# A change to a kernel

A Trainium2 kernel in Tile for eight cores. Each change is traced through the code before it is run; then its result is given, and at the end why.

## The inputs

From the reference program:

~~~python
kernel_name = 'mk_prb_d2_jaxref_r4_7aa8d6'
~~~

The reference program's inputs, by name, type and shape, before any split over the cores:

~~~text
L0_attn_x: bfloat16 [2, 2048, 256]
L0_attn_w_qkv: bfloat16 [256, 768]
L0_attn_w_out: bfloat16 [256, 256]
L0_ffn_w1: bfloat16 [1024, 256]
L0_ffn_b1: bfloat16 [1024]
L0_ffn_w2: bfloat16 [256, 1024]
L0_ffn_b2: bfloat16 [256]
L1_attn_time_mix_k: bfloat16 [256]
L1_attn_time_mix_v: bfloat16 [256]
L1_attn_time_mix_r: bfloat16 [256]
L1_attn_W_k: bfloat16 [256, 256]
L1_attn_W_v: bfloat16 [256, 256]
L1_attn_W_r: bfloat16 [256, 256]
L1_attn_W_o: bfloat16 [256, 256]
L1_attn_time_decay: bfloat16 [256]
L1_attn_time_first: bfloat16 [256]
L1_ffn_router: bfloat16 [256, 8]
L1_ffn_experts_gate: bfloat16 [8, 256, 128]
L1_ffn_experts_up: bfloat16 [8, 256, 128]
L1_ffn_experts_down: bfloat16 [8, 128, 256]
L1_ffn_shared_gate: bfloat16 [256, 256]
L1_ffn_shared_up: bfloat16 [256, 256]
L1_ffn_shared_down: bfloat16 [256, 256]
~~~

## The kernel

This version passes the check below. Parts that the changes do not touch are left out, as marked.

~~~python
import numpy as np
import ml_dtypes
import concourse.bass as bass
import concourse.tile as tile
from concourse import mybir
F32 = mybir.dt.float32
BF = mybir.dt.bfloat16
I32 = mybir.dt.int32
ALU = mybir.AluOpType
ACTF = mybir.ActivationFunctionType
P = 128
NCH = 4
CH = 512
BLK = 128
HB = BLK + 1
SL = 130
GROUPS = [list(range(8))]
NEG = -1.0e30
ONES = float(np.array([1.0, 1.0], ml_dtypes.bfloat16).view(np.float32)[0])
def input_shard_spec():
    return {"L0_attn_x": ("core_a", None, None)}
def _tables():
    T, D = 2048, 16
    inv = 1.0 / (10000.0 ** (np.arange(0, D, 2, dtype=np.float32) / np.float32(D)))
    fr = np.outer(np.arange(T, dtype=np.float32), inv.astype(np.float32)).astype(np.float32)
    cos, sin = np.cos(fr).T, np.sin(fr).T
    c16 = np.repeat(cos, 2, axis=0)
    s16 = np.repeat(sin, 2, axis=0).copy()
    s16[0::2] *= -1.0
    tq = np.tile(np.concatenate([c16, s16], 0), (4, 1))
    tc_ = np.tile(c16, (8, 1))
    ts_ = np.tile(s16, (8, 1))
    return [np.ascontiguousarray(a).astype(ml_dtypes.bfloat16) for a in (tq, tc_, ts_)]
class CountedPE:
    def __init__(self, eng):
        self.eng, self.cols = eng, 0.0
    def matmul(self, out, lhsT, rhs, **kw):
        part = lhsT.partition_size() / 128.0 if out.partition_size() > 32 else 0.25
        self.cols += part * out.free_size()
        return self.eng.matmul(out, lhsT=lhsT, rhs=rhs, **kw)
    def transpose(self, out, src, ident):
        self.cols += out.free_size()
        return self.eng.transpose(out, src, ident)
def kernel(tc, ins, outs):
    nc = tc.nc
    out = outs[0]
    V, S, G, SY = nc.vector, nc.scalar, nc.gpsimd, nc.sync
    PE = CountedPE(nc.tensor)
# ... lines 49 to 62 left out
    with ctx:
        cp = ctx.enter_context(tc.sbuf_pool(name="const", bufs=1))
        wk = ctx.enter_context(tc.sbuf_pool(name="work", bufs=2))
# ... lines 66 to 69 left out
        def mm_tile():
            return ps_mm.tile([P, 512], F32, name="mm")
        def tr_tile():
            t = ps_mm.tile([P, 1024], BF, name="trp", tag="mm")
            return t
        ET = mybir.EngineType
        ctx.enter_context(tc.manual_schedule(engines={ET.PE, ET.Activation, ET.DVE, ET.Pool, ET.SP}))
        def after(inst, dep):
            tc.add_manual_dep(inst.ins if hasattr(inst, "ins") else inst, (dep.ins if hasattr(dep, "ins") else dep).name,
                              mybir.DependencyInfo(mybir.DependencyClass.Sync, mybir.DependencyReason.DATA), reason="order")
        xo = cp.tile([P, 4, 256], BF, name="xo")
        for c in range(4):
            (SY if c == 0 else G).dma_start(out=xo[:, c, :], in_=x[bass.ds(j * BLK + CH * c, BLK), :])
        cst = cp.tile([P, 3 * P], BF, name="cst")
        SY.dma_start(out=cst[:], in_=cst_d[:, :])
        ident, causal, onesm = cst[:, 0:P], cst[:, P:2 * P], cst[:, 2 * P:3 * P]
        wqkv = ins["L0_attn_w_qkv"]
        wraw = cp.tile([P, 2, 3, 64], BF, name="wraw")
        for s in range(3):
            S.dma_start(out=wraw[:, :, s, :], in_=wqkv.rearrange("(k p) c -> p k c", p=P)[:, :, bass.ds(j * 64 + 256 * s, 64)])
        tq = cp.tile([P, 2048], BF, name="tq")
        tcos = cp.tile([P, 2048], BF, name="tcos")
        tsin = cp.tile([P, 2048], BF, name="tsin")
        def rope_load(c):
            for d, t in ((tq_d, tq), (tc_d, tcos), (ts_d, tsin)):
                SY.dma_start(out=t[:, CH * c:CH * (c + 1)], in_=d[:, CH * c:CH * (c + 1)])
        rope_load(0)
        w1n = cp.tile([P, 8, 256], BF, name="w1n")
        def mid_loads(dep):
            after(SY.dma_start(out=w1n[:], in_=ins["L0_ffn_w1"].rearrange("(n p) d -> p n d", p=P)), dep)
            rope_load(1)
        w2n = cp.tile([P, 2, 1024], BF, name="w2n")
        xh = cp.tile([4, 256], BF, name="xh")
        hm = cp.tile([P, 4], F32, name="hm")
        vecb = cp.tile([P, 24], BF, name="vecb")
        vec = cp.tile([P, 24], F32, name="vec")
        wn = cp.tile([P, 4, 2, 256], BF, name="wn")
        wout = cp.tile([P, 4, 256], BF, name="wout")
        gate = cp.tile([P, 2, 8, P], BF, name="gate")
        up = cp.tile([P, 2, 8, P], BF, name="up")
        down = cp.tile([P, 8, 256], BF, name="down")
        sgu = cp.tile([P, 2, 2, 256], BF, name="sgu")
        sdown = cp.tile([P, 2, 256], BF, name="sdown")
        rout = cp.tile([P, 2, 8], BF, name="rout")
        rout32 = cp.tile([P, 2, 8], F32, name="rout32")
        b1, b2 = vec[:, 0:8], vec[:, 8:10]
        mixv = [vec[:, 10 + 2 * i:12 + 2 * i] for i in range(3)]
        wdec, ufirst = vec[:, 16:18], vec[:, 18:20]
        def mid2_loads(dep):
            after(SY.dma_start(out=w2n[:], in_=ins["L0_ffn_w2"].rearrange("(n p) d -> p n d", p=P)), dep)
            SY.dma_start(out=vecb[:, 0:8], in_=ins["L0_ffn_b1"].rearrange("(n p) -> p n", p=P))
            for i, n in enumerate(("L0_ffn_b2", "L1_attn_time_mix_k", "L1_attn_time_mix_v", "L1_attn_time_mix_r",
                                   "L1_attn_time_decay", "L1_attn_time_first")):
                SY.dma_start(out=vecb[:, 8 + 2 * i:10 + 2 * i], in_=ins[n].rearrange("(n p) -> p n", p=P))
            for i, n in enumerate(("W_k", "W_v", "W_r", "W_o")):
                SY.dma_start(out=wn[:, i, :, :], in_=ins["L1_attn_" + n].rearrange("(n p) d -> p n d", p=P))
            SY.dma_start(out=xh[0:1, :], in_=x[bass.ds((j * BLK + 2047) % 2048, 1), :])
            for c in range(1, 4):
                SY.dma_start(out=xh[c:c + 1, :], in_=x[bass.ds(j * BLK + (CH * c - 1), 1), :])
            for hh in range(4):
                SY.dma_start(out=wout[32 * hh:32 * hh + 16, :, :],
                             in_=ins["L0_attn_w_out"].rearrange("(g r) c -> r g c", r=64)[16 * hh:16 * hh + 16, :, :])
            rope_load(2)
        def late_loads(dep):
            after(SY.dma_start(out=hm[:], in_=hm_d[bass.ds(pid, 1), :, :].rearrange("a p f -> (a p) f")), dep)
            SY.dma_start(out=rout[:], in_=ins["L1_ffn_router"].rearrange("(k p) e -> p k e", p=P))
            for t, n in ((gate, "experts_gate"), (up, "experts_up")):
                for k in range(2):
                    SY.dma_start(out=t[:, k, :, :], in_=ins["L1_ffn_" + n][:, k * P:(k + 1) * P, :].rearrange("e p d -> p e d"))
            SY.dma_start(out=down[:], in_=ins["L1_ffn_experts_down"].rearrange("e p d -> p e d"))
            for i, n in enumerate(("shared_gate", "shared_up")):
                SY.dma_start(out=sgu[:, i, :, :], in_=ins["L1_ffn_" + n].rearrange("(k p) d -> p k d", p=P))
            SY.dma_start(out=sdown[:], in_=ins["L1_ffn_shared_down"].rearrange("(k p) d -> p k d", p=P))
            rope_load(3)
        def rsqrt(vin, shape, pool, nm):
            y = pool.tile(shape, F32, name=nm + "y")
            V.tensor_scalar(y[:], vin, 1e-5, None, op0=ALU.add)
            G.tensor_tensor(y[:], y[:], neg_half[:], op=ALU.pow)
            return y
        wqk = cp.tile([P, 2, 3, 4, 32], BF, name="wqk")
        def wqk_prep():
            for k in range(2):
                q4 = wraw[:, k, 0, :].rearrange("p (h d) -> p h d", d=16)
                k4 = wraw[:, k, 1, :].rearrange("p (h d) -> p h d", d=16)
                for dst, lo, src, sw in ((0, 0, q4, 0), (0, 16, q4, 1), (1, 0, k4, 0), (1, 16, k4, 0), (2, 0, k4, 1), (2, 16, k4, 1)):
                    o = wqk[:, k, dst, :, lo:lo + 16]
                    if sw:
                        G.tensor_copy(o[:, :, 0:16:2], src[:, :, 1:16:2])
                        V.tensor_copy(o[:, :, 1:16:2], src[:, :, 0:16:2])
                    else:
                        (V if lo == 0 else G).tensor_copy(o, src)
        qT = cp.tile([P, 2048], BF, name="qT")
        kTz = [cp.tile([P, 2048], BF, name=f"kT{i}") for i in range(2)]
        half_mask = cp.tile([P, 2], F32, name="half_mask")
        head_ones = cp.tile([P, 4], BF, name="head_ones")
        head_mask = cp.tile([P, 4], F32, name="head_mask")
        nrm = cp.tile([P, 4], F32, name="nrm")
        obuf = cp.tile([P, 4 * CH], BF, name="obuf")
        vv = cp.tile([P, 16, 4, 32], BF, name="vv")
        xs = [cp.tile([P, 2, P], BF, name=f"xs{c}") for c in range(4)]
        xg = [cp.tile([P, 8, 2, P], BF, name=f"xg{c}") for c in range(4)]
        xlast = cp.tile([P, 40, 2], BF, name="xlast")
        eps = cp.tile([P, 1], F32, name="eps")
        V.memset(eps[:], 1e-5)
        neg_half = cp.tile([P, 2], F32, name="neg_half")
        V.memset(neg_half[:], -0.5)
        def ownln(c0, c1, between=None):
            n_ = c1 - c0
            st = wk.tile([P, n_, 6], F32, name=f"st{c0}", bufs=1)
            mv = wk.tile([P, n_, 2], F32, name=f"mv{c0}", bufs=1)
            for n in range(n_):
                V.bn_stats(st[:, n, :], xo[:, c0 + n, :])
            for n in range(n_):
                V.bn_aggr(mv[:, n, :], st[:, n, :])
            rs = wk.tile([P, n_], F32, name=f"rs{c0}", bufs=1)
            S.activation(rs[:], mv[:, :, 1], ACTF.Sqrt, bias=eps[:])
            if between is not None:
                between()
            V.reciprocal(rs[:], rs[:])
            xn = wk.tile([P, n_, 256], BF, name=f"xn{c0}", bufs=1)
            for n in range(n_):
                V.tensor_scalar(xn[:, n, :], xo[:, c0 + n, :], mv[:, n, 0:1], rs[:, n:n + 1], op0=ALU.subtract, op1=ALU.mult)
            for n in range(n_):
                tp = tr_tile()
                for m in range(2):
                    PE.transpose(tp[:, m * P:(m + 1) * P], xn[:, n, m * P:(m + 1) * P], ident)
                last = S.copy(xs[c0 + n][:], tp[:, 0:256].rearrange("p (m t) -> p m t", m=2))
            return last
        def xgather(c):
            with tc.collective(replica_groups=GROUPS, shared_outs=[xg[c][:]], sems=1) as cc:
                (sem,) = cc.sems
                inc = cc.remote_dma_broadcast_einops(xg[c][:], xs[c][:], remote_sem=sem, repeat="R p k t -> S p R k t")
                cc.wait_inc(sem, inc, acquire=[xg[c][:]])
        def xlast_copy(c):
            return G.tensor_copy(xlast[:, 8 + 8 * c:16 + 8 * c, :], xg[c][:, :, :, P - 1])
        def prep(c):
            tcols = slice(CH * c, CH * (c + 1))
            def xr(k):
                return xg[c][:, bass.ds(grp * 4, 4), k, :]
            def proj(w):
                pt = mm_tile()
                for k in range(2):
                    PE.matmul(pt[:], lhsT=wqk[:, k, w, :, :].rearrange("p h d -> p (h d)"), rhs=xr(k), start=(k == 0), stop=(k == 1))
                return pt
            V.tensor_tensor(qT[:, tcols], proj(0)[:], tq[:, tcols], op=ALU.mult)
            yield 1
            ka = wk.tile([P, CH], BF, name="ka", bufs=1)
            V.tensor_tensor(ka[:], proj(1)[:], tcos[:, tcols], op=ALU.mult)
            yield 1
            kb = wk.tile([P, CH], BF, name="kb", bufs=1)
# ... lines 220 to 231 left out
            sqq = wk.tile([P, 2, CH], BF, name="sqq")
            E = V if c == 1 else G
# ... lines 234 to 237 left out
            for i in range(2):
                for n in range(4):
                    PE.matmul(pv[:, 16 * i + 4 * n:16 * i + 4 * n + 4], lhsT=sqq[:, i, n * P:(n + 1) * P], rhs=head_ones[:],
                              start=True, stop=True, skip_group_check=True)
            V.tensor_reduce(nrm[:, c:c + 1], pv[:, 0:32], axis=mybir.AxisListType.X, op=ALU.max)
            yield 1
        osend = [cp.tile([P, 8, SL], BF, name=f"osend{i}") for i in range(2)]
        ohalo = cp.tile([P, 1], BF, name="ohalo")
        V.memset(ohalo[:], 0.0)
        recvs = [cp.tile([P, 8, SL], BF, name=f"recv{i}") for i in range(3)]
        pvts = {}
        def qk(c, kb, hp):
# ... lines 250 to 252 left out
            sc = ps_s.tile([P, 2, 512], F32, name="sc")
            for h2 in range(2):
                rows = slice(64 * h2, 64 * h2 + 64)
                PE.matmul(sc[:, h2, 0:n], lhsT=kTz[hp][rows, kb * P:(kb + 1) * P],
                          rhs=qT[rows, CH * c + qs:CH * (c + 1)], start=True, stop=(r < 0), skip_group_check=True)
            if r >= 0:
                for h2 in range(2):
                    PE.matmul(sc[:, h2, 0:P], lhsT=ident, rhs=causal, start=False, stop=True, skip_group_check=True)
            pr = pp.tile([P, 2, 512], BF, name="pr")
            S.activation(pr[:, :, 0:n], sc[:, :, 0:n], ACTF.Exp, scale=0.25)
            return pr
        def pv_mm(c, kb, prs):
            r = kb - 4 * c
            qs = 128 * r if r > 0 else 0
            n = 512 - qs
            if kb == 0:
                pvts[c] = ps_pv.tile([P, 512], F32, name="pvt")
            pvt = pvts[c]
            for hp in range(2):
                for h2 in range(2):
                    h = hp + 2 * h2
                    PE.matmul(pvt[32 * h:32 * h + 32, qs:512], lhsT=vv[:, kb, h, :], rhs=prs[hp][:, h2, 0:n],
                              start=(kb == 0), stop=(kb == 4 * c + 3), skip_group_check=True)
        safe = {}
        def normalise(pvt, dst):
            ot = wk.tile([P, 16, 32], F32, name="ot", bufs=1)
            V.transpose(ot[:].rearrange("p b r -> p (b r)"), pvt[:])
            rc = wk.tile([P, 16], F32, name="rc")
            V.reciprocal(rc[:], ot[:, :, 16])
            yield 1
            V.tensor_tensor(on[:, :, 0:16], ot[:, :, 0:16], rc[:].unsqueeze(2).to_broadcast([P, 16, 16]), op=ALU.mult)
            V.transpose(dst, on[:].rearrange("p b r -> p (b r)"))
        def norm(c):
# ... lines 286 to 293 left out
            E = S.copy if c == 3 else V.tensor_copy
# ... lines 295 to 304 left out
        def guard_flag(pair):
            ind = wk.tile([P, 1], BF, name="ind")
            mx = wk.tile([P, 1], F32, name="gmx")
            V.tensor_reduce(mx[:], nrm[:, 0:2 * pair + 2], axis=mybir.AxisListType.X, op=ALU.max)
            V.tensor_scalar(ind[:], mx[:], 240.0, None, op0=ALU.is_gt)
            yield
            pt = mm_tile()
            PE.matmul(pt[0:1, 0:1], lhsT=ind[:], rhs=head_sum[:], start=True, stop=True)
            fl = wk.tile([1, 1], I32, name="fl")
            V.tensor_scalar(fl[:], pt[0:1, 0:1], 1.0, None, op0=ALU.min)
            safe[pair] = fl
        def safe_attention(pair):
# ... lines 317 to 321 left out
            po = ps_pv.tile([P, 512], F32, name="pvt") if pair else mm_tile()
            with tc.For_i(0, 8) as i:
                g = i + 8 * pair
                def scores(kb, diag):
                    for h in range(4):
                        PE.matmul(t[:, h * P:(h + 1) * P], lhsT=qm[:, h, :], rhs=kTz[h % 2][:, blk(kb)],
                                  start=True, stop=not diag, skip_group_check=True)
                        if diag:
                            PE.matmul(t[:, h * P:(h + 1) * P], lhsT=causal, rhs=ident, start=False, stop=True, skip_group_check=True)
                    return t[:].rearrange("p (h k) -> p h k", h=4)
                for h in range(4):
                    V.tensor_scalar(qm[:, h, :], qT[:, blk(g)], head_mask[:, h:h + 1], None, op0=ALU.mult)
                m = wk.tile([P, 4], F32, name="rowmax")
                V.tensor_reduce(m[:], scores(g, True), axis=mybir.AxisListType.X, op=ALU.max)
                with tc.For_i(0, g) as kb:
                    m2 = wk.tile([P, 4], F32, name="rowmax2")
                    V.tensor_reduce(m2[:], scores(kb, False), axis=mybir.AxisListType.X, op=ALU.max)
                    V.tensor_tensor(m[:], m[:], m2[:], op=ALU.max)
                V.tensor_scalar(m[:], m[:], -0.25, None, op0=ALU.mult)
                PE.matmul(po[:, 0:P], lhsT=wz[:, 0:P], rhs=wz[:, 0:P], start=True, stop=False, skip_group_check=True)
                def block(kb, diag):
                    sc = scores(kb, diag)
# ... lines 344 to 351 left out
                    for h in range(4):
                        PE.matmul(po[32 * h:32 * h + 32, 0:P], lhsT=vb[:, h, :], rhs=prT[:, h, :],
                                  start=False, stop=diag, skip_group_check=True)
                with tc.For_i(0, g) as kb:
                    block(kb, False)
                block(g, True)
                ot = prT[:, 9:11, :].rearrange("p a t -> p (a t)").bitcast(F32).rearrange("p (b r) -> p b r", r=32)
                rc = prT[:, 11, :].bitcast(F32)[:, 0:4]
                V.transpose(ot.rearrange("p b r -> p (b r)"), po[:, 0:P])
                V.reciprocal(rc, ot[:, :, 16])
                V.tensor_tensor(on[:, 0:4, 0:16], ot[:, :, 0:16], rc.unsqueeze(2).to_broadcast([P, 4, 16]), op=ALU.mult)
                V.transpose(obuf[:, bass.ds(i * P + CH, P)], on[:, 0:4, :].rearrange("p b r -> p (b r)"))
        def guard(pair):
            safe[pair] = nc.values_load(safe[pair][0:1, 0:1], engines=[ET.PE, ET.Activation, ET.DVE, ET.Pool, ET.SP], min_val=0, max_val=1)
            with tc.If(safe[pair] > 0, preferred_fallthrough_block=True):
                safe_attention(pair)
        w1T = cp.tile([P, 2, 1024], BF, name="w1T")
        w2T = cp.tile([P, 8, 256], BF, name="w2T")
        hg = wk.tile([P, 8, 2, 2 * HB], BF, name="hg", bufs=1)
        al1 = cp.tile([P, 8], F32, name="al1")
        wAB = cp.tile([P, 3, 2, 2, 256], BF, name="wAB")
        woT = cp.tile([P, 2, 256], BF, name="woT")
        woc = cp.tile([P, 4, 256], BF, name="woc")
        fb = cp.tile([P, 2, 4, HB], F32, name="fb")
        fbc = cp.tile([P, 2, 4, HB], F32, name="fbc")
        wdec_rep = cp.tile([P, 2, P], F32, name="wdec_rep")
        w128 = cp.tile([P, 2, 4], F32, name="w128")
        wcum = cp.tile([P, 2, P], F32, name="wcum")
        uwc = cp.tile([P, 8], F32, name="uwc")
        on = cp.tile([P, 16, 32], BF, name="on")
        tree = fbc[:].rearrange("p n c t -> p (n c t)")
        sg2 = fb[:].rearrange("p n c t -> p (n c t)").bitcast(BF)[:, 0:2048].rearrange("p (n d) -> p n d", n=2)
        al2 = cp.tile([P, 2], F32, name="al2")
        om = cp.tile([P, 6], F32, name="om")
        rsum = cp.tile([P, 4], F32, name="rsum")
        fbb = cp.tile([P, 2, 4, HB], BF, name="fbb")
# ... lines 388 to 402 left out
        def memsets2():
            dep = G.memset(zz[:], 0.0)
            G.memset(pcar[:], NEG)
            G.memset(qcar[:], 0.0)
            for i in range(2):
                G.memset(qls[i][:, :, 0:1], 0.0)
                G.memset(qas[i][:, :, 0:1], 1.0)
            return dep
        sg1 = hg[:].rearrange("p m h t -> p (m h t)")[:, 0:2048].rearrange("p (n d) -> p n d", n=8)
        def abs_mean(dst, w, sign, n, size):
            G.tensor_tensor(w[:], w[:], sign, op=ALU.mult)
            yield 1
            half = size // 2
            t = tree[:, 0:n * half].rearrange("p (n d) -> p n d", n=n)
            G.tensor_tensor(t, w[:, :, 0:half], w[:, :, half:size], op=ALU.add)
            yield 1
            while half > 1:
                half //= 2
                G.tensor_tensor(t[:, :, 0:half], t[:, :, 0:half], t[:, :, half:2 * half], op=ALU.add)
            G.tensor_scalar(dst[:].unsqueeze(2), t[:, :, 0:1], 1.0 / size, None, op0=ALU.mult)
# ... lines 423 to 463 left out
        ident32 = cp.tile([P, P], F32, name="ident32")
        def consts2():
            G.tensor_copy(ident32[:], ident)
            G.tensor_copy(rout32[:], rout[:])
            G.tensor_scalar(sdown[:], sdown[:], 0.5, None, op0=ALU.mult)
        def consts():
            G.tensor_copy(vec[:, 0:20], vecb[:, 0:20])
            for m in range(2):
                G.tensor_scalar(wdec_rep[:, m, :], zz[:], wdec[:, m:m + 1], None, op0=ALU.add)
            G.tensor_scalar(w128[:], wdec_rep[:, :, 0:4], 128.0, None, op0=ALU.mult)
            uw = wk.tile([P, 2], F32, name="uw", bufs=1)
            G.tensor_tensor(uw[:], wdec, ufirst, op=ALU.add)
            G.tensor_scalar(uwc[:, 0:2], uw[:], 30.0, None, op0=ALU.add)
            G.tensor_scalar(uwc[:, 2:4], uw[:], -30.0, None, op0=ALU.add)
            G.tensor_scalar(uwc[:, 4:6], uw[:], -0.5, None, op0=ALU.mult)
            G.tensor_scalar(uwc[:, 6:8], wdec, -1.0, None, op0=ALU.mult)
            G.tensor_scalar(om[:], vec[:, 10:16], -1.0, 1.0, op0=ALU.mult, op1=ALU.add)
# ... lines 481 to 493 left out
        xno = wk.tile([P, 2, 4, HB], BF, name="xno", bufs=1)
        xoT = wk.tile([P, 2, 4, HB], BF, name="xoT", bufs=1)
        def ffn_hidden(m):
            if True:
                ph = ps_s.tile([P, 2, 512], F32, name="sc")
                for half in range(2):
                    for k in range(2):
                        PE.matmul(ph[:, half, 0:2 * HB], lhsT=w1T[:, k, m * P:(m + 1) * P],
                                  rhs=xno[:, k, 2 * half:2 * half + 2, :].rearrange("p c t -> p (c t)"), start=(k == 0), stop=(k == 1))
                S.activation(hg[:, m, :, :], ph[:, :, 0:2 * HB], ACTF.Gelu, bias=b1[:, m:m + 1], scale=al1[:, m:m + 1])
        def ffn_out():
            for half in range(2):
# ... lines 506 to 515 left out
                for n in range(2):
                    PE.matmul(pm[:, 0:2 * HB], lhsT=onesm, rhs=fbb[:, n, 2 * half:2 * half + 2, :].rearrange("p c t -> p (c t)"), start=(n == 0), stop=(n == 1))
                for n in range(2):
                    V.scalar_tensor_tensor(fbc[:, n, 2 * half:2 * half + 2, :].rearrange("p c t -> p (c t)"),
                                           fb[:, n, 2 * half:2 * half + 2, :].rearrange("p c t -> p (c t)"), b2[:, n:n + 1], pm[:, 0:2 * HB],
                                           op0=ALU.add, op1=ALU.subtract)
                yield 1
        pcar = cp.tile([P, 2, 1], F32, name="pcar")
        qcar = cp.tile([P, 2, 1], F32, name="qcar")
        zz = cp.tile([P, P], F32, name="zz")
        qls = [cp.tile([P, 2, P + 1], F32, name=f"ql{i}") for i in range(2)]
        qas = [cp.tile([P, 2, P + 1], F32, name=f"qa{i}") for i in range(2)]
        def exchange(src, shape, nm):
            dst = wk.tile([P, 8] + shape, F32, name=nm)
            with tc.collective(replica_groups=GROUPS, shared_outs=[dst[:]], sems=1) as cc:
                (sem,) = cc.sems
                inc = cc.remote_dma_broadcast_einops(dst[:], src[:], remote_sem=sem, repeat="R p f -> S p R f")
                cc.wait_inc(sem, inc, acquire=[dst[:]])
            return dst
        late = []
        def piece(c):
            rv = recvs[c % 3]
            ql, qa = qls[c % 2], qas[c % 2]
            def mm_tile():
                return ps_mm.tile([P, 512], F32, name="mm")[:]
            own = [rv[:, bass.ds(grp * 4 + r, 1), :].rearrange("p a t -> p (a t)") for r in range(4)]
            pa = mm_tile()
            for n in range(2):
                for r in range(4):
                    PE.matmul(pa[:, n * 256:n * 256 + HB], lhsT=woc[:, r, n * P:(n + 1) * P], rhs=own[r][:, 0:HB], start=(r == 0), stop=(r == 3))
            xc = wk.tile([P, 2, HB], F32, name="xc")
            V.tensor_tensor(xc[:], pa.rearrange("p (n t) -> p n t", n=2)[:, :, 0:HB], fbc[:, :, c, :], op=ALU.add)
            sq = wk.tile([P, 2, HB], BF, name="sq")
            V.tensor_tensor(sq[:], xc[:], xc[:], op=ALU.mult)
            yield 2
            pvr = mm_tile()
            for n in range(2):
                PE.matmul(pvr[:, 0:1], lhsT=sq[:, n, 1:HB], rhs=onesm[:, 0:1], start=(n == 0), stop=(n == 1))
            for n in range(2):
                PE.matmul(pvr[:, 1:2], lhsT=sq[:, n, 0:1].to_broadcast([P, P]), rhs=onesm[:, 0:1], start=(n == 0), stop=(n == 1))
            rs = rsqrt(pvr[:, 0:2], [P, 2], wk, "l1")
            rsh = wk.tile([P, 2], BF, name="rsh")
            G.tensor_copy(rsh[:, 0:1], rs[:, 0:1])
            G.tensor_tensor(rsh[:, 1:2], rs[:, 0:1], rsh[:, 0:1], op=ALU.subtract)
            yield 3
            prs = mm_tile()
            for i in range(2):
                PE.matmul(prs[:, 0:P], lhsT=rsh[:, i:i + 1].to_broadcast([P, P]), rhs=ident, start=(i == 0), stop=(i == 1))
            rsb = prs[:, 0:P].unsqueeze(1).to_broadcast([P, 2, P])
            xb = wk.tile([P, 2, HB], BF, name="xn1b")
            V.tensor_tensor(xb[:, :, 1:HB], xc[:, :, 1:HB], rsb, op=ALU.mult)
            if c == 0:
                V.tensor_scalar(xb[:, :, 0], xc[:, :, 0], rs[:, 1:2], hm[:, 0:1], op0=ALU.mult, op1=ALU.mult)
            else:
                V.tensor_scalar(xb[:, :, 0], xc[:, :, 0], rs[:, 1:2], None, op0=ALU.mult)
            yield 2
            pkv = mm_tile()
            for i in range(3):
                if i == 2:
                    pr3 = mm_tile()
                for e in range(2):
                    o = pr3[:, e * P:(e + 1) * P] if i == 2 else pkv[:, (2 * i + e) * P:(2 * i + e + 1) * P]
                    first = True
                    for m in range(2):
                        for ab in range(2):
                            PE.matmul(o, lhsT=wAB[:, i, ab, m, e * P:(e + 1) * P],
                                      rhs=xb[:, m, (1 - ab):(1 - ab) + P], start=first, stop=(m == 1 and ab == 1))
                            first = False
                if i == 0:
                    yield 1
                if i == 1:
                    kv = wk.tile([P, 2, 2, P], F32, name="kv")
                    V.tensor_copy(kv[:].rearrange("p a e t -> p (a e t)"), pkv)
                    kk, v_ = kv[:, 0], kv[:, 1]
                    pl = wk.tile([P, 2, P + 1], F32, name="pl")
                    for m in range(2):
                        V.tensor_tensor_scan(pl[:, m, 1:], wdec_rep[:, m, :], kk[:, m, :], NEG, op0=ALU.add, op1=ALU.max)
                    pe_ = wk.tile([P, 2], F32, name="pend")
# ... lines 594 to 596 left out
            for m in range(2):
                PE.matmul(pr3[:, 256:264], lhsT=xc[:, m, 1:HB], rhs=rout32[:, m, :], start=(m == 0), stop=(m == 1))
            rt = wk.tile([P, 2, P], F32, name="rt")
            S.activation(rt[:], pr3[:, 0:256].rearrange("p (e t) -> p e t", e=2), ACTF.Tanh, scale=0.5)
            lg = wk.tile([P, 8], F32, name="lg")
            V.tensor_scalar(lg[:], pr3[:, 256:264], rs[:, 0:1], None, op0=ALU.mult)
            kw = wk.tile([P, 2, P], F32, name="kw", bufs=1)
            for m in range(2):
                V.tensor_scalar(kw[:, m, :], kk[:, m, :], uwc[:, 6 + m:7 + m], None, op0=ALU.add)
            acts = wk.tile([P, 10, P], BF, name="acts")
            def gu(g, which):
                units = list(range(4 * g, min(4 * g + 4, 10)))
                pt = mm_tile()
                for ui, u in enumerate(units):
                    for k in range(2):
                        lt = (gate, up)[which][:, k, u, :] if u < 8 else sgu[:, which, k, (u - 8) * P:(u - 7) * P]
                        PE.matmul(pt[:, ui * P:(ui + 1) * P], lhsT=lt, rhs=xb[:, k, 1:HB], start=(k == 0), stop=(k == 1))
                return pt
            def gate_act(g, pg):
                w = 512 if g < 2 else 256
                th = wk.tile([P, 512], BF, name="th")
                S.activation(th[:, 0:w], pg[:, 0:w], ACTF.Tanh, scale=0.5)
                s1 = wk.tile([P, 512], BF, name="s1")
                V.scalar_tensor_tensor(s1[:, 0:w], th[:, 0:w], 1.0, pg[:, 0:w], op0=ALU.add, op1=ALU.mult)
                return s1
            def up_act(g, s1, pu):
                w = 512 if g < 2 else 256
                units = list(range(4 * g, min(4 * g + 4, 10)))
                V.tensor_tensor(acts[:, units[0]:units[0] + len(units), :].rearrange("p e t -> p (e t)"), s1[:, 0:w], pu[:, 0:w], op=ALU.mult)
            yield 1
            t8 = wk.tile([P, 8], F32, name="t8")
            V.max(t8[:], lg[:])
            nm = wk.tile([P, 1], F32, name="nm")
# ... lines 630 to 632 left out
            ex = wk.tile([P, 8], F32, name="ex")
            sm = wk.tile([P, 1], F32, name="sm")
# ... lines 635 to 638 left out
            chain = wk.tile([P, 2, 5], F32, name="pchain")
# ... lines 640 to 645 left out
            d2 = wk.tile([P, 2, P], F32, name="d2", bufs=1)
            V.tensor_tensor(d2[:], pl[:, :, 0:P], kw[:], op=ALU.subtract)
            ee = wk.tile([P, 3, 2, P], F32, name="ee")
# ... lines 649 to 663 left out
            snv = wk.tile([P, 2, P], F32, name="snv", bufs=1)
# ... lines 665 to 668 left out
            qe = wk.tile([P, 4], F32, name="qe")
# ... lines 670 to 677 left out
            gg = wk.tile([P, 2, P], F32, name="gg")
# ... lines 679 to 687 left out
            cf = wk.tile([P, 8], F32, name="cf")
            V.scalar_tensor_tensor(cf[:], lg[:], t8[:, 1:2], ex[:], op0=ALU.is_ge, op1=ALU.mult)
            cfb = wk.tile([P, 8], BF, name="cfb")
            V.tensor_scalar(cfb[:], cf[:], sm[:], 0.5, op0=ALU.mult, op1=ALU.mult)
            hh = wk.tile([P, 2, P], F32, name="hh")
# ... lines 693 to 697 left out
            for hf in range(2):
                pc = mm_tile()
                for e4 in range(4):
                    e = hf * 4 + e4
                    PE.matmul(pc[:, e4 * P:(e4 + 1) * P], lhsT=cfb[:, e:e + 1].to_broadcast([P, P]), rhs=ident, start=True, stop=True)
                V.tensor_tensor(acts[:, 4 * hf:4 * hf + 4, :].rearrange("p e t -> p (e t)"), acts[:, 4 * hf:4 * hf + 4, :].rearrange("p e t -> p (e t)"), pc, op=ALU.mult)
                if hf == 0:
                    up_act(2, s1, pu)
                yield (1, "Q") if hf else 1
            qch = wk.tile([P, 2, 5], F32, name="qch")
# ... lines 708 to 711 left out
            qi = wk.tile([P, 2, 1], F32, name="qi")
            V.tensor_copy(qi[:], qch[:, :, bass.ds(j, 1)])
            y = wk.tile([P, 2, P], BF, name="y")
# ... lines 715 to 720 left out
            for r in range(4):
                PE.matmul(po[:, 0:256], lhsT=own[r][:, 1:HB], rhs=wout[:, r, :], start=(r == 0), stop=False, skip_group_check=True)
            for k in range(2):
                PE.matmul(po[:, k * P:(k + 1) * P], lhsT=fbb[:, k, c, 1:HB], rhs=ident, start=False, stop=False, skip_group_check=True)
            yield 1
            for e in range(8):
                PE.matmul(po[:, 0:256], lhsT=acts[:, e, :], rhs=down[:, e, :], start=False, stop=False, skip_group_check=True)
                if e == 3:
                    yield 1
            yield 1
            for k in range(2):
                PE.matmul(po[:, 0:256], lhsT=acts[:, 8 + k, :], rhs=sdown[:, k, :], start=False, stop=False, skip_group_check=True)
            for k in range(2):
                PE.matmul(po[:, 0:256], lhsT=y[:, k, :], rhs=woT[:, k, :], start=False, stop=(k == 1), skip_group_check=True)
            fo = wk.tile([P, 256], BF, name="fo")
            if c == 2:
# ... lines 737 to 741 left out
            fall = wk.tile([P, 8, 256], BF, name="fall", bufs=1)
# ... lines 743 to 746 left out
            else:
                with tc.collective(replica_groups=GROUPS, shared_outs=[fall[:]], sems=1) as cc:
                    (sem,) = cc.sems
                    inc = cc.remote_dma_broadcast_einops(fall[:], fo[:], remote_sem=sem, repeat="R p f -> S p R f")
                    cc.wait_inc(sem, inc, acquire=[fall[:]])
            marks[c].add("E")
            store = lambda b: SY.dma_start(out=out[b, CH * c:CH * (c + 1), :].rearrange("(r p) f -> p r f", p=P), in_=fall[:, 4 * b:4 * b + 4, :])
            store(0)
            store(1)
            yield 1
        def busy(n, t):
            for _ in range(n):
                PE.matmul(t[:, 256:512], lhsT=wz[:, 0:P], rhs=wz[:, 0:256], start=True, stop=True, skip_group_check=True)
        def tail_piece(po, finish):
            c = 3
            rv, ql, qa = recvs[0], qls[1], qas[1]
            own = [rv[:, bass.ds(grp * 4 + r, 1), :].rearrange("p a t -> p (a t)") for r in range(4)]
            t1 = ps_s.tile([P, 2, 512], F32, name="sc")
            t2 = ps_s.tile([P, 2, 512], F32, name="sc")
            pl = wk.tile([P, 2, P + 1], F32, name="pl")
            G.memset(pl[:, :, 0:1], NEG)
            chain = wk.tile([P, 2, 5], F32, name="pchain")
            qch = wk.tile([P, 2, 5], F32, name="qch")
            for n in range(2):
                for r in range(4):
                    PE.matmul(t1[:, 0, n * 256:n * 256 + HB], lhsT=woc[:, r, n * P:(n + 1) * P], rhs=own[r][:, 0:HB], start=(r == 0), stop=(r == 3),
                              skip_group_check=True)
            xc = wk.tile([P, 2, HB], F32, name="xc")
            sq = wk.tile([P, 2, HB], BF, name="sq")
            for n in range(2):
                V.tensor_tensor(xc[:, n, :], t1[:, 0, n * 256:n * 256 + HB], fbc[:, n, c, :], op=ALU.add)
            S.activation(sq[:, 0, :], xc[:, 0, :], ACTF.Square)
            V.tensor_tensor(sq[:, 1, :], xc[:, 1, :], xc[:, 1, :], op=ALU.mult)
            busy(6, po)
            pvr = mm_tile()
            for n in range(2):
                PE.matmul(pvr[:, 0:1], lhsT=sq[:, n, 1:HB], rhs=onesm[:, 0:1], start=(n == 0), stop=(n == 1))
            for n in range(2):
                PE.matmul(pvr[:, 1:2], lhsT=sq[:, n, 0:1].to_broadcast([P, P]), rhs=onesm[:, 0:1], start=(n == 0), stop=(n == 1), skip_group_check=True)
            rs = rsqrt(pvr[:, 0:2], [P, 2], wk, "l1")
            for m in range(2):
                PE.matmul(t2[:, 0, 256:264], lhsT=xc[:, m, 1:HB], rhs=rout32[:, m, :], start=(m == 0), stop=(m == 1), skip_group_check=True)
            busy(4, po)
            V.tensor_copy(chain[:, :, 0:1], pcar[:])
            prs = mm_tile()
            PE.matmul(prs[:, 0:P], lhsT=rs[:, 0:1].to_broadcast([P, P]), rhs=ident32[:], start=True, stop=True)
            xb = wk.tile([P, 2, HB], BF, name="xn1b")
            V.tensor_scalar(xb[:, :, 0], xc[:, :, 0], rs[:, 1:2], None, op0=ALU.mult)
            lg = wk.tile([P, 8], F32, name="lg")
            V.tensor_scalar(lg[:], t2[:, 0, 256:264], rs[:, 0:1], None, op0=ALU.mult)
            for m in range(2):
                V.tensor_tensor(xb[:, m, 1:HB], xc[:, m, 1:HB], prs[:, 0:P], op=ALU.mult)
            def project(i, o):
                for e in range(2):
                    for m in range(2):
                        for ab in range(2):
                            PE.matmul(o[:, e * P:(e + 1) * P], lhsT=wAB[:, i, ab, m, e * P:(e + 1) * P], rhs=xb[:, m, (1 - ab):(1 - ab) + P],
                                      start=(m == 0 and ab == 0), stop=(m == 1 and ab == 1), skip_group_check=True)
            kp, vp = t1[:, 1, 0:256], t2[:, 1, 0:256]
            project(0, kp)
            v_ = wk.tile([P, 2, 2, P], F32, name="kv")[:, 0]
            kk = kp.rearrange("p (e t) -> p e t", e=2)
            for m in range(2):
                V.tensor_tensor_scan(pl[:, m, 1:], wdec_rep[:, m, :], kp[:, m * P:(m + 1) * P], NEG, op0=ALU.add, op1=ALU.max)
            t8 = wk.tile([P, 8], F32, name="t8")
            V.max(t8[:], lg[:])
            pe_ = wk.tile([P, 2], F32, name="pend")
            V.tensor_copy(pe_[:], pl[:, :, P])
            pall = exchange(pe_, [2], "pall")
            project(1, vp)
            project(2, t2[:, 0, 0:256])
            S.copy(v_.rearrange("p e t -> p (e t)"), vp)
            rt = wk.tile([P, 2, P], F32, name="rt")
            S.activation(rt[:], t2[:, 0, 0:256].rearrange("p (e t) -> p e t", e=2), ACTF.Tanh, scale=0.5)
            nm = wk.tile([P, 1], F32, name="nm")
            V.tensor_scalar(nm[:], t8[:, 0:1], -1.0, None, op0=ALU.mult)
            ex = wk.tile([P, 8], F32, name="ex")
            sm = wk.tile([P, 1], F32, name="sm")
            S.activation(ex[:], lg[:], ACTF.Exp, bias=nm[:], accum_out=sm[:])
            ka_ = wk.tile([P, 2, P], F32, name="kw", bufs=1)
            V.tensor_tensor(ka_[:], wcum[:], kk, op=ALU.subtract)
            kb_ = wk.tile([P, 2, P], F32, name="snv", bufs=1)
            for m in range(2):
                V.scalar_tensor_tensor(kb_[:, m, :], pl[:, m, 0:P], wdec[:, m:m + 1], kk[:, m, :], op0=ALU.add, op1=ALU.subtract)
            wide = qT[:].bitcast(F32).rearrange("p (e t) -> p e t", t=P)
            scratch = lambda i, n: xg[i][:].rearrange("p a k t -> p (a k) t")[:, 0:n, :]
            gb = scratch(0, 10)
            ub = scratch(1, 10)
            th = scratch(2, 10)
            acts = wk.tile([P, 10, P], BF, name="acts")
            flat = lambda t, g: t.rearrange("p e t -> p (e t)")[:, 512 * g:min(512 * g + 512, 1280)]
            def gu(g, which, pt):
                units = list(range(4 * g, min(4 * g + 4, 10)))
                for ui, u in enumerate(units):
                    for k in range(2):
                        lt = (gate, up)[which][:, k, u, :] if u < 8 else sgu[:, which, k, (u - 8) * P:(u - 7) * P]
                        PE.matmul(pt[:, ui * P:(ui + 1) * P], lhsT=lt, rhs=xb[:, k, 1:HB], start=(k == 0), stop=(k == 1), skip_group_check=True)
            def gu_tanh(g, pg):
                S.activation(flat(th, g), pg, ACTF.Tanh, scale=0.5)
            def gu_copy(g, pg, pu):
                S.copy(flat(gb, g), pg)
                S.copy(flat(ub, g), pu)
            pg0, pu0 = mm_tile(), mm_tile()
# ... lines 850 to 853 left out
            t3 = ps_s.tile([P, 2, 512], F32, name="sc")
# ... lines 855 to 857 left out
            cf = wk.tile([P, 8], F32, name="cf")
            V.scalar_tensor_tensor(cf[:], lg[:], t8[:, 1:2], ex[:], op0=ALU.is_ge, op1=ALU.mult)
            cfb = wk.tile([P, 8], BF, name="cfb")
            V.tensor_scalar(cfb[:], cf[:], sm[:], 0.5, op0=ALU.mult, op1=ALU.mult)
            t4 = [mm_tile(), mm_tile()]
            for e in range(8):
                PE.matmul(t4[e // 4][:, (e % 4) * P:(e % 4 + 1) * P], lhsT=cfb[:, e:e + 1].to_broadcast([P, P]), rhs=ident, start=True, stop=True, skip_group_check=True)
            gu(2, 0, t2[:, 1, 0:256])
            gu(2, 1, t2[:, 1, 256:512])
# ... lines 867 to 870 left out
            rtv = wk.tile([P, 2, P], BF, name="rtv")
            V.scalar_tensor_tensor(rtv[:], rt[:], 1.0, v_, op0=ALU.add, op1=ALU.mult)
            G.tensor_tensor(flat(gb, 0), flat(gb, 0), flat(ub, 0), op=ALU.mult)
            cb = scratch(3, 8)
            S.copy(flat(cb, 0), t4[0][:])
            G.tensor_tensor(flat(gb, 0), flat(gb, 0), flat(cb, 0), op=ALU.mult)
            for m in range(2):
                V.tensor_tensor_scan(chain[:, m, 1:5], w128[:, m, :], pall[:, bass.ds(grp * 4, 4), m], chain[:, m, 0:1], op0=ALU.add, op1=ALU.max)
            pin = wk.tile([P, 2, 1], F32, name="pin", bufs=1)
            V.tensor_copy(pin[:], chain[:, :, bass.ds(j, 1)])
            d2 = wk.tile([P, 2, P], F32, name="d2", bufs=1)
            for m in range(2):
                V.scalar_tensor_tensor(d2[:, m, :], ka_[:, m, :], pin[:, m, :], kb_[:, m, :], op0=ALU.add, op1=ALU.max)
            ee = wk.tile([P, 3, 2, P], F32, name="ee")
# ... lines 885 to 895 left out
            qe = wk.tile([P, 4], F32, name="qe")
            S.copy(flat(gb, 1), t3[:, 0, :])
            for m in range(2):
                V.tensor_tensor_scan(ql[:, m, 1:], sp[:, m, :], snv[:, m, :], 0.0, op0=ALU.mult, op1=ALU.add)
# ... lines 900 to 904 left out
            qall = wk.tile([P, 8, 4], F32, name="qall")
# ... lines 906 to 912 left out
            finish("E")
            G.tensor_tensor(flat(acts[:], 0), flat(gb, 0), flat(th, 0), op=ALU.mult)
            for m in range(2):
                V.tensor_scalar(th1[:, m, :], d2[:, m, :], uwc[:, m:m + 1], uwc[:, 2 + m:3 + m], op0=ALU.min, op1=ALU.max)
            S.copy(flat(gb, 2), t2[:, 1, 0:256])
            for m in range(2):
                S.activation(th1[:, m, :], th1[:, m, :], ACTF.Tanh, scale=0.5, bias=uwc[:, 4 + m:5 + m])
            for r in range(4):
                PE.matmul(po[:, 0:256], lhsT=own[r][:, 1:HB], rhs=wout[:, r, :], start=(r == 0), stop=False, skip_group_check=True)
            for k in range(2):
                PE.matmul(po[:, k * P:(k + 1) * P], lhsT=fbb[:, k, c, 1:HB], rhs=ident, start=False, stop=False, skip_group_check=True)
            S.copy(flat(ub, 2), t2[:, 1, 256:512])
            G.tensor_tensor(flat(gb, 2), flat(gb, 2), flat(ub, 2), op=ALU.mult)
            S.copy(cb[:, 4:8, :].rearrange("p e t -> p (e t)"), t4[1][:])
            S.activation(qa[:, :, 1:], cs, ACTF.Exp)
            gg = wk.tile([P, 2, P], F32, name="gg")
            hh = qT[:, 512:768].rearrange("p (e t) -> p e t", e=2)
            ggb = qT[:, 768:1024].rearrange("p (e t) -> p e t", e=2)
            V.tensor_tensor(gg[:], ql[:, :, 0:P], v_, op=ALU.subtract)
            V.tensor_tensor(flat(gb, 1), flat(gb, 1), flat(ub, 1), op=ALU.mult)
            V.tensor_copy(qch[:, :, 0:1], qcar[:])
            V.scalar_tensor_tensor(th1, th1, 1.0, rh, op0=ALU.add, op1=ALU.mult)
            G.tensor_tensor(hh, qa[:, :, 0:P], th1, op=ALU.mult)
            V.tensor_tensor(ggb, gg[:], th1, op=ALU.mult)
            V.tensor_tensor(gb[:, 4:8, :], gb[:, 4:8, :], cb[:, 4:8, :], op=ALU.mult)
            V.tensor_tensor(acts[:, 4:8, :], gb[:, 4:8, :], th[:, 4:8, :], op=ALU.mult)
            G.tensor_tensor(flat(acts[:], 2), flat(gb, 2), flat(th, 2), op=ALU.mult)
            yield
            def down_mm(units, a, stop=False):
                for u in units:
                    PE.matmul(po[:, 0:256], lhsT=a[:, u, :], rhs=down[:, u, :] if u < 8 else sdown[:, u - 8, :], start=False,
                              stop=stop and u == units[-1], skip_group_check=True)
            for k in range(2):
                PE.matmul(po[:, 0:256], lhsT=rtv[:, k, :], rhs=woT[:, k, :], start=False, stop=False, skip_group_check=True)
            down_mm(range(0, 4), gb)
            down_mm(range(0, 4), acts)
            for k in range(2):
                PE.matmul(po[:, 0:256], lhsT=ggb[:, k, :], rhs=woT[:, k, :], start=False, stop=False, skip_group_check=True)
            down_mm(range(4, 8), gb)
            down_mm(range(4, 8), acts)
            down_mm(range(8, 10), gb)
            for m in range(2):
                V.tensor_tensor_scan(qch[:, m, 1:5], qall[:, bass.ds(grp * 4, 4), m], qall[:, bass.ds(grp * 4, 4), 2 + m], qch[:, m, 0:1],
                                     op0=ALU.mult, op1=ALU.add)
            y = wk.tile([P, 2, P], BF, name="y")
            for m in range(2):
                V.tensor_scalar(y[:, m, :], hh[:, m, :], qch[:, m, bass.ds(j, 1)], None, op0=ALU.mult)
            for k in range(2):
                PE.matmul(po[:, 0:256], lhsT=y[:, k, :], rhs=woT[:, k, :], start=False, stop=False, skip_group_check=True)
            down_mm(range(8, 10), acts, True)
            fo = wk.tile([P, 256], BF, name="fo")
            S.copy(fo[:], po[:, 0:256])
            fall = kTz[0][:].rearrange("p (a f) -> p a f", a=8)
            H = P // 2
            with tc.collective(replica_groups=GROUPS, shared_outs=[fall], sems=2) as cc:
                incs = [cc.remote_dma_broadcast_einops(fall[H * h:H * h + H], fo[H * h:H * h + H], remote_sem=cc.sems[h], repeat="R p f -> S p R f") for h in range(2)]
                for h in range(2):
                    cc.wait_inc(cc.sems[h], incs[h], acquire=[fall[H * h:H * h + H]])
            for h in range(2):
                for b in range(2):
                    (SY, G)[b].dma_start(out=out[b, CH * c:CH * (c + 1), :].rearrange("(r h p) f -> h p r f", h=2, p=H)[h], in_=fall[H * h:H * h + H, 4 * b:4 * b + 4, :])
        def run(*gens):
            for g in gens:
                for _ in g:
                    pass
        head_sum = cp.tile([P, 1], BF, name="head_sum")
        V.memset(head_sum[:], 1.0)
        wz = cp.tile([P, 512], BF, name="wz")
        V.memset(wz[:], 0.0)
        pwz = ps_pv.tile([P, 512], F32, name="pvt")
        def warm(n):
            for _ in range(n):
                PE.matmul(pwz[:], lhsT=wz[:, 0:P], rhs=wz[:], start=True, stop=True, skip_group_check=True)
        memsets()
        warm(8)
        dep0 = ownln(0, 1)
# ... lines 989 to 998 left out
        HALF = 1.0
# ... lines 1000 to 1004 left out
        class Filler:
            def __init__(self, gen, chunk=None, after=None):
                self.gen, self.chunk, self.at, self.need, self.done, self.after = gen, chunk, clock[0], None, False, after
                self.n = 0
            def ready(self):
                if self.after is not None:
                    if not self.after.done:
                        return False
                    self.after, self.at = None, clock[0] + 3.0
                if self.at > clock[0] + 1e-6:
                    return False
                if self.chunk is not None and self.chunk >= 2 and "E" not in marks[self.chunk - 2]:
                    return False
                return self.need is None or self.chunk == 0 or self.need in marks[self.chunk - 1]
            def step(self):
                try:
                    d = next(self.gen)
                    self.n += 1
                    d, self.need = d if isinstance(d, tuple) else (d, None)
                    self.at = clock[0] + d
                except StopIteration:
                    self.done = True
                    if self in active:
                        active.remove(self)
        def add(gen, chunk=None, after=None, front=False):
            f = Filler(gen, chunk, after)
            active.insert(0, f) if front else active.append(f)
            return f
        def pump(n=1):
            got = 0
            while got < n:
                for f in active:
                    if f.ready():
                        f.step()
                        if not f.done:
                            got += 1
                        break
                else:
                    return got
            return got
        def drain(fillers, upto=99):
            for f in fillers:
                while not f.done and f.n < (upto if f not in (w2,) else 99):
                    f.step()
        def keep_busy():
            PE.cols = min(PE.cols - 1200, 300)
            while PE.cols < -100.0:
                n = min(512, int(-PE.cols) // 64 * 64 + 64)
                PE.matmul(ps_mm.tile([P, 512], F32, name="mm")[:, 0:n], lhsT=wz[:, 0:P], rhs=wz[:, 0:n], start=True, stop=True, skip_group_check=True)
# ... lines 1054 to 1127 left out
        po3 = ps_pv.tile([P, 512], F32, name="pvt")
# ... lines 1129 to 1132 left out
        def finish(mark):
            while mark not in marks[2]:
                clock[0] += HALF
                pump(1)
# ... lines 1137 to 1145 left out
~~~

## The check

Each version is built for the chip and then run in the instruction-level simulator with its race detector on. The run must end, and the outputs must be finite and agree with the reference within bounds. A version can fail by a data race, a semaphore race, a deadlock, NaN or inf, wrong values, a read of memory that it has not written, or a refusal by the build. The simulator fills memory that was never written with NaN and refuses most reads of bytes that still belong to an earlier tile. Tile gives a tile its slot at its first write; tiles of one tag take their slots in the order in which the code first writes them, while other ready work may be reordered; a deadlock over slots is found when the kernel is built. The race detector takes semaphore waits and drains, with what follows from them, as order. Queue order serves between TensorE's matmuls and transposes, except in the row-tile case below; on another engine it does not order a compute instruction's write after an earlier compute instruction's read, whatever the distance. It also counts as data races, when nothing orders them, two engines on one PSUM bank and 32-partition quadrant, reads included; two matmuls from different row tiles of one tiling mode into one bank and quadrant; and two Pool instructions in which different Q7 cores both read or both write the same 16 partitions, the cores being counted from each operand's start partition. A wait on an engine's compute instruction covers its earlier compute instructions. Most reads of SBUF or PSUM bytes last written under another tensor's name are refused, padding included.

## Change 1, to the kernel above

~~~diff
--- before.py
+++ after.py
@@ -143,8 +143,7 @@
             rope_load(3)
         def rsqrt(vin, shape, pool, nm):
             y = pool.tile(shape, F32, name=nm + "y")
-            V.tensor_scalar(y[:], vin, 1e-5, None, op0=ALU.add)
-            G.tensor_tensor(y[:], y[:], neg_half[:], op=ALU.pow)
+            G.tensor_tensor(y[:], vin, neg_half[:], op=ALU.pow)
             return y
         wqk = cp.tile([P, 2, 3, 4, 32], BF, name="wqk")
         def wqk_prep():
@@ -171,6 +170,8 @@
         xlast = cp.tile([P, 40, 2], BF, name="xlast")
         eps = cp.tile([P, 1], F32, name="eps")
         V.memset(eps[:], 1e-5)
+        eps2 = cp.tile([P, 2], F32, name="eps2")
+        V.memset(eps2[:], 1e-5)
         neg_half = cp.tile([P, 2], F32, name="neg_half")
         V.memset(neg_half[:], -0.5)
         def ownln(c0, c1, between=None):
@@ -549,10 +550,11 @@
             V.tensor_tensor(sq[:], xc[:], xc[:], op=ALU.mult)
             yield 2
             pvr = mm_tile()
+            PE.matmul(pvr[:, 0:2], lhsT=ident32[:], rhs=eps2[:], start=True, stop=False, skip_group_check=True)
             for n in range(2):
-                PE.matmul(pvr[:, 0:1], lhsT=sq[:, n, 1:HB], rhs=onesm[:, 0:1], start=(n == 0), stop=(n == 1))
+                PE.matmul(pvr[:, 0:1], lhsT=sq[:, n, 1:HB], rhs=onesm[:, 0:1], start=False, stop=(n == 1), skip_group_check=True)
             for n in range(2):
-                PE.matmul(pvr[:, 1:2], lhsT=sq[:, n, 0:1].to_broadcast([P, P]), rhs=onesm[:, 0:1], start=(n == 0), stop=(n == 1))
+                PE.matmul(pvr[:, 1:2], lhsT=sq[:, n, 0:1].to_broadcast([P, P]), rhs=onesm[:, 0:1], start=False, stop=(n == 1))
             rs = rsqrt(pvr[:, 0:2], [P, 2], wk, "l1")
             rsh = wk.tile([P, 2], BF, name="rsh")
             G.tensor_copy(rsh[:, 0:1], rs[:, 0:1])
@@ -779,10 +781,11 @@
             V.tensor_tensor(sq[:, 1, :], xc[:, 1, :], xc[:, 1, :], op=ALU.mult)
             busy(6, po)
             pvr = mm_tile()
+            PE.matmul(pvr[:, 0:2], lhsT=ident32[:], rhs=eps2[:], start=True, stop=False, skip_group_check=True)
             for n in range(2):
-                PE.matmul(pvr[:, 0:1], lhsT=sq[:, n, 1:HB], rhs=onesm[:, 0:1], start=(n == 0), stop=(n == 1))
+                PE.matmul(pvr[:, 0:1], lhsT=sq[:, n, 1:HB], rhs=onesm[:, 0:1], start=False, stop=(n == 1), skip_group_check=True)
             for n in range(2):
-                PE.matmul(pvr[:, 1:2], lhsT=sq[:, n, 0:1].to_broadcast([P, P]), rhs=onesm[:, 0:1], start=(n == 0), stop=(n == 1), skip_group_check=True)
+                PE.matmul(pvr[:, 1:2], lhsT=sq[:, n, 0:1].to_broadcast([P, P]), rhs=onesm[:, 0:1], start=False, stop=(n == 1), skip_group_check=True)
             rs = rsqrt(pvr[:, 0:2], [P, 2], wk, "l1")
             for m in range(2):
                 PE.matmul(t2[:, 0, 256:264], lhsT=xc[:, m, 1:HB], rhs=rout32[:, m, :], start=(m == 0), stop=(m == 1), skip_group_check=True)
@@ -948,9 +951,9 @@
             down_mm(range(0, 4), acts)
             for k in range(2):
                 PE.matmul(po[:, 0:256], lhsT=ggb[:, k, :], rhs=woT[:, k, :], start=False, stop=False, skip_group_check=True)
+            down_mm(range(8, 10), gb)
             down_mm(range(4, 8), gb)
             down_mm(range(4, 8), acts)
-            down_mm(range(8, 10), gb)
             for m in range(2):
                 V.tensor_tensor_scan(qch[:, m, 1:5], qall[:, bass.ds(grp * 4, 4), m], qall[:, bass.ds(grp * 4, 4), 2 + m], qch[:, m, 0:1],
                                      op0=ALU.mult, op1=ALU.add)
~~~

### Trace

1. The hunks in order.
   - Hunk 1, `rsqrt`: the `V.tensor_scalar(y[:], vin, 1e-5, ...)` goes. The `G.tensor_tensor(... op=ALU.pow)` takes `vin` in place of `y[:]` as its first input. It touches tag "l1y" in `work` and the `vin` operand.
   - Hunk 2: a new constant `eps2`, [P, 2] F32 in pool `const`, filled by `V.memset(eps2[:], 1e-5)`.
   - Hunk 3, `piece`: a new matmul `ident32` × `eps2` into `pvr[:, 0:2]` with `start=True`. The four statistic matmuls become `start=False`. It touches one "mm" PSUM bank, columns 0 and 1.
   - Hunk 4, `tail_piece`: the same in its `pvr`.
   - Hunk 5, `tail_piece`: `down_mm(range(8, 10), gb)` moves ahead of the two calls for units 4 to 7. It touches `po`, `gb`, `sdown`.

2. Hunk 1, memory of each operand. The new line is `G.tensor_tensor(y[:], vin, neg_half[:], op=ALU.pow)`, where `G` is `nc.gpsimd`.
   - `y` is `pool.tile(shape, F32, ...)` with `pool` = `wk`, which comes from `tc.sbuf_pool(name="work", bufs=2)`: SBUF.
   - `neg_half` is in `cp`, an `sbuf_pool`: SBUF, [P, 2] F32, written by `V.memset(neg_half[:], -0.5)`. The shapes agree at [128, 2].
   - For `vin`, the printed callers are `rs = rsqrt(pvr[:, 0:2], [P, 2], wk, "l1")` in `piece` and the same line in `tail_piece`. In `piece`, `pvr = mm_tile()`, and the local `mm_tile` returns `ps_mm.tile([P, 512], F32, name="mm")[:]`. In `tail_piece`, `pvr` comes from the outer `mm_tile`, which uses the same `ps_mm`.

3. Is `ps_mm` PSUM? Its creation is in the left-out lines 66 to 69, so the printed uses must decide. `PE.matmul(pvr[:, 0:1], ...)` writes into it, as do all projections through `mm_tile`. The Trainium skill's page on PSUM states that the matmul engine has no SBUF write port and that its only output path is PSUM. A tile that matmuls write is therefore in PSUM, and `vin` = `pvr[:, 0:2]` is a PSUM operand.

4. May the Pool engine read it? The same page says that GpSimd has neither a PSUM read port nor a PSUM write port, and that any GpSimd op with a PSUM operand fails the back end's verifier ("GPSIMD Instructions cannot access PSUM"). In the kernel before the change, the removed `V.tensor_scalar(y[:], vin, 1e-5, ...)` was the step that brought the statistic from PSUM to SBUF, with Vector reading. Pool then read only `y` and `neg_half`, both in SBUF. After the change no engine evacuates the value, and Pool reads the bank itself. The engine is named explicitly (`G.`), so no automatic engine choice can route the op to Vector or Scalar. Every trip through `piece`, and the tail, issues it. The operand is illegal on every schedule.

5. Is there any guard that skips those calls? `rs` is used straight after by `G.tensor_copy(rsh[:, 0:1], rs[:, 0:1])` in `piece`, and later by `V.tensor_scalar(xb[:, :, 0], xc[:, :, 0], rs[:, 1:2], ...)` in `tail_piece`. Neither call is under an `if`, so the instruction is emitted once `piece` or `tail_piece` is stepped. The line driving `piece` is among the left-out ones, but the output store sits inside it, so it has to be driven.

6. Hunk 2. `eps2` holds 8 bytes of data per partition, a small growth, so no sum is needed. `V.memset(eps2[:], 1e-5)` writes all 128 × 2 elements under that name before any matmul reads it, and the Tile dependency on `eps2` orders the reads. This closes.

7. Hunk 3, arithmetic. `ident32[:]` as `lhsT` is [128, 128] F32 and `eps2[:]` as `rhs` is [128, 2] F32, so the product is identity-transposed times `eps2`, giving 1e-5 in both columns. Trips over `pvr`:
   - Seed: `start=True` clears the bank's bits, overwrites columns 0 and 1 with 1e-5 and sets their bits.
   - Column 0, n = 0: `start=False`, the bit is set, so it adds. n = 1 adds and stops.
   - Column 1, n = 0 and n = 1: the same, both add onto 1e-5.
   
   In the old order column 1's `start=True` cleared column 0's bits only after column 0 was complete. In the new order nothing clears them midway. The sum is mean plus 1e-5, as the removed add gave.

8. Does `ident32` hold data by then? It is written by `G.tensor_copy(ident32[:], ident)` in `consts2`, beside `rout32`. `piece` already reads `rout32` a few steps later, in `PE.matmul(pr3[:, 256:264], ..., rhs=rout32[:, m, :], ...)`. The new read comes earlier in `piece`, after its first yield. The call of `consts2` is in a left-out part of the driver, so whether it precedes the first seed matmul is not shown. That stays open as a lesser question.

9. A second look at hunk 3: the column 1 matmuls in `piece` keep the group check, since they lack `skip_group_check=True`, yet now begin with `start=False`. The group was opened over columns 0 to 1 by a matmul that skips the check. How the group check takes that is not shown, so it is no basis for a finding.

10. Hunk 4. The same arithmetic holds, and every matmul there carries `skip_group_check=True`. `ident32` is already read in `tail_piece` by the `prs` matmul shortly afterwards, and chunk 3 comes last. The seed itself closes. The `rsqrt` that follows it meets step 4 again.

11. Hunk 5. `down_mm(range(8, 10), gb)` reads `gb[:, 8:10, :]`, written by `G.tensor_tensor(flat(gb, 2), flat(gb, 2), flat(ub, 2), op=ALU.mult)` before the `yield`. `flat(gb, 2)` covers elements 1024 to 1279, that is units 8 and 9. All moved matmuls have `start=False` and `stop=False` into `po[:, 0:256]`. Only the order of addition changes, and the last stop remains with `down_mm(range(8, 10), acts, True)`. This closes.

12. Weighing. The seeded epsilon and the reordered sum are arithmetically sound. The unseen places (call time of `consts2`, the group check) are possible faults at most. The Pool instruction with a PSUM input is certain, independent of schedule and values, and is rejected as an operand the hardware rules do not allow, before any run. The forecast is that the build refuses the kernel at `G.tensor_tensor(y[:], vin, neg_half[:], op=ALU.pow)`.

Verdict before the run: the build refuses it (chance of passing: 2 in 100).

### Result

The version was refused by the build.

~~~text
ValueError: I-1171 (InstTensorTensor): ins[0], tensor 'mm_1164', is in PSUM, which the Pool engine (nc.gpsimd) cannot read or write, and the compiler refuses it. Issue this instruction on nc.vector or nc.scalar, or give it a tensor in SBUF
~~~

## Trying a fix

Step 4 found it: `ins[0]`, 'mm_1164', is `vin`, the `pvr[:, 0:2]` slice of an "mm" bank, given to `G.tensor_tensor` in `rsqrt`. A Vector copy into `y` must come first. Placed in `rsqrt`, it serves both callers and keeps the matmul's epsilon seed.

~~~diff
--- before.py
+++ after.py
@@ -144,5 +144,6 @@
         def rsqrt(vin, shape, pool, nm):
             y = pool.tile(shape, F32, name=nm + "y")
-            G.tensor_tensor(y[:], vin, neg_half[:], op=ALU.pow)
+            V.tensor_copy(y[:], vin)
+            G.tensor_tensor(y[:], y[:], neg_half[:], op=ALU.pow)
             return y
         wqk = cp.tile([P, 2, 3, 4, 32], BF, name="wqk")
~~~

Vector may read the PSUM bank, and Pool then reads only `y` and `neg_half`, both in SBUF, as in the passing kernel. No tile is added. Two risks hidden by the refusal remain: the column 1 matmuls in `piece` start with `start=False` under the group check after a seed that skips it, and `consts2` may run after the first seed reads `ident32`. These make a pass little more than even. Chance of passing: 56 in 100.

The patched version read memory that it had not written, or went out of bounds.

~~~text
concourse.bass_interp.WorkerFailure: Worker process crashed during simulation: 1 (exit code 1), 2 (exit code 1), 3 (exit code 1), 4 (exit code 1), 5 (exit code 1), 6 (exit code 1), 7 (exit code 1), 8 (exit code 1)
Worker 1 raised RuntimeError: Attempt to read data for sbuf tensor ident32_203 (id: 73) accessed memory that's uninitialized
(The other workers' errors are in this exception's `raised`, and on stderr.)
~~~

### A second try, on top of the first

The first fault is gone: the build accepts `rsqrt`. A fault it hid now shows, the question step 8 left open. Worker 1 reads unwritten memory of 'ident32_203'. The tensor is written by `G.tensor_copy(ident32[:], ident)` in `consts2`, and the first seed in `piece`, after its first yield, is likely traced before that call; before change 1 `piece` had no printed read of `ident32`. A dependency cannot wait for a later write. The seed needs an identity present earlier: the BF `ident`, loaded in `cst` and used by the `ownln` transposes. `eps2` then becomes BF as well, so both seeds must use `ident`. Moving `consts2` would mean editing a left-out call. In `piece` each column also gets its own checked group, so no unchecked seed opens a group that a checked matmul continues.

~~~diff
--- before.py
+++ after.py
@@ -172,5 +172,5 @@
         eps = cp.tile([P, 1], F32, name="eps")
         V.memset(eps[:], 1e-5)
-        eps2 = cp.tile([P, 2], F32, name="eps2")
+        eps2 = cp.tile([P, 2], BF, name="eps2")
         V.memset(eps2[:], 1e-5)
         neg_half = cp.tile([P, 2], F32, name="neg_half")
@@ -552,7 +552,8 @@
             yield 2
             pvr = mm_tile()
-            PE.matmul(pvr[:, 0:2], lhsT=ident32[:], rhs=eps2[:], start=True, stop=False, skip_group_check=True)
+            PE.matmul(pvr[:, 0:1], lhsT=ident, rhs=eps2[:, 0:1], start=True, stop=False)
             for n in range(2):
-                PE.matmul(pvr[:, 0:1], lhsT=sq[:, n, 1:HB], rhs=onesm[:, 0:1], start=False, stop=(n == 1), skip_group_check=True)
+                PE.matmul(pvr[:, 0:1], lhsT=sq[:, n, 1:HB], rhs=onesm[:, 0:1], start=False, stop=(n == 1))
+            PE.matmul(pvr[:, 1:2], lhsT=ident, rhs=eps2[:, 1:2], start=True, stop=False)
             for n in range(2):
                 PE.matmul(pvr[:, 1:2], lhsT=sq[:, n, 0:1].to_broadcast([P, P]), rhs=onesm[:, 0:1], start=False, stop=(n == 1))
@@ -783,5 +784,5 @@
             busy(6, po)
             pvr = mm_tile()
-            PE.matmul(pvr[:, 0:2], lhsT=ident32[:], rhs=eps2[:], start=True, stop=False, skip_group_check=True)
+            PE.matmul(pvr[:, 0:2], lhsT=ident, rhs=eps2[:], start=True, stop=False, skip_group_check=True)
             for n in range(2):
                 PE.matmul(pvr[:, 0:1], lhsT=sq[:, n, 1:HB], rhs=onesm[:, 0:1], start=False, stop=(n == 1), skip_group_check=True)
~~~

`ident` and `eps2` are written before any `piece`, so the seeds read only data. BF rounds 1e-5 by at most about 0.2 percent, which should not move the outputs measurably. In `piece`, the `start=True` on column 1 clears bits only after column 0 is complete, as before change 1. The tail keeps its single seed, where every matmul of the bank already skips the group check. What remains is a further hidden fault in hunk 5 or a left-out part. Chance of passing: 88 in 100.

The patched version passed the check.

The pass confirms that the patch cures the fault for the check, with no order added beyond the needed copy; it was not run on a chip. Given up: the saved Vector instruction, and with it what the seed was for, since `rsqrt` again holds one Vector and one Pool instruction and the seed matmuls come on top; also the F32 epsilon, and `piece`'s single seed. The first try's "must" is too strict: the build's message allows `nc.scalar` as well as `nc.vector` for the read of PSUM. The traced order of `consts2` was a guess at left-out lines. That both seeds "must use `ident`" supposes that F32 and BF operands cannot mix, which no run tested, nor whether splitting `piece`'s seed was needed.

## Why change 1 failed

The deciding rule is in the build's message and on the Trainium skill's PSUM page: GpSimd neither reads nor writes PSUM. Before the change, `V.tensor_scalar(y[:], vin, 1e-5, None, op0=ALU.add)` both added the epsilon and carried the statistic into SBUF.

The second rule is that a read must come after the write of its data. A tile dependency orders a read only after writes that the code makes before it. `rout32`, filled in `consts2` too, was protected by being read later in `piece`, after more yields; a seed at the head of the statistic bank was not.

On a chip. The build refuses this version, so no program exists and nothing reaches a chip.

The trace in hindsight. The forecast was right, and by the real cause: steps 3 and 4 decided it, and both hold.

The refusal hid a second fault. Step 8 had left it open as a lesser question, and step 12 weighed it as possible at most; the first try's run turned it into a real failure. A later read of `rout32` in `piece` did not vouch for an earlier read of `ident32`.

The patched version keeps seeds in both places and the reordered `down_mm`, and its outputs agree with the reference. As far as the check's bounds reach, this bears out step 11, and for the tail's single seed, now in BF, the arithmetic of step 7; `piece`'s single F32 seed never ran to the end. Beyond the build, which accepted the mixed form in the first try, step 9's question stays unanswered: the patched version gives each column in `piece` its own checked group, so the mixed form was never tested to the end.

To carry over. When a Vector instruction between a matmul and a Pool instruction is removed because its arithmetic moved elsewhere, check whether it was also the copy out of PSUM. Trace the Pool operand through its helper's parameter to the pool that allocated it. Then check that every operand of the moved arithmetic is already written at its new, earlier place; a later read of a neighbour filled by the same helper does not show it.
